# A change to a kernel

A Trainium2 kernel in raw Bass. Each change is traced through the code before it is run; then its result is given, and at the end why.

## The kernel

This version passes the check below. Parts that the changes do not touch are left out, as marked.

~~~python
import itertools
from contextlib import ExitStack
import concourse.bass as bass
from concourse import mybir
F32 = mybir.dt.float32
BF16 = mybir.dt.bfloat16
I32 = mybir.dt.int32
ALU = mybir.AluOpType
ACT = mybir.ActivationFunctionType
AX_X = mybir.AxisListType.X
D = 128
R = 125
T = 4
C = R * T
EPS = 1e-5
TINY = 1e-16
BIG = 1e30
SKIP = 1 << 20
# ... lines 19 to 24 stand in the diff
    def __init__(self, eng, sem):
        self.eng, self.sem, self.k = eng, sem, 0
    def step(self, ins):
        ins.then_inc(self.sem, 1)
        self.k += 1
        self.eng.wait_ge(self.sem, self.k)
def gnn_kernel(nc, x, src, dst, srcP, dstP, eattrT, etype3, etype8, eweight, ntype3, ntypeP, Wq, Wk, Wv, We, gate,
               bias0, W1T, b1, W2, b2, Wr, WeT, beT, WnT, bn, ident_d, out):
    N, E = x.shape[0], src.shape[0]
    NC, EC = N // C, E // C
# ... lines 35 to 38 left out
    NT = WeT.shape[1]
# ... lines 40 to 50 left out
    slot_d = nc.dram_tensor("slot_d", [N, 1], I32).ap()
    ctx = ExitStack()
    with ctx:
        def sb(name, shape, dt=F32):
            return ctx.enter_context(nc.sbuf_tensor(name, shape, dt))
        def sem(name):
            return ctx.enter_context(nc.semaphore(name))
        def two(make, name, *a):
            return [make(f"{name}{i}", *a) for i in range(2)]
# ... lines 60 to 80 left out
        src_all, dst_all, nxt_all, last_all = (sb(n, [R, EC, T], I32) for n in ("src_all", "dst_all", "nxt_all", "last_all"))
# ... lines 82 to 87 left out
        fill = sb("fill", [R, N // R], I32)
        eid = sb("eid", [R, EC, T], I32)
        slot_all, ntd_all = sb("slot_all", [R, EC, T], I32), sb("ntd_all", [R, EC, T], I32)
# ... lines 91 to 98 stand in the diff
        G = 8
        bst = two(sb, "bst", [R, G * T, 6])
        msum, mdif, ve, seed, rst, nmr, tmp = (two(sb, n, [R, G * T]) for n in
                                                   ("msum", "mdif", "ve", "seed", "rst", "nmr", "tmp"))
        xs, xd = [sb(f"xs{i}", [R, T, D]) for i in range(3)], two(sb, "xd", [R, T, D])
        st, dt = sb("st", [D, R, T]), sb("dt", [D, R, T])
        stf, dtf = (a[:, :, :].rearrange("d p j -> d (p j)") for a in (st, dt))
        ea = two(sb, "ea", [ED + 1, C])
        same = two(sb, "same", [D, C])
        aux = two(sb, "aux", [D, C])
        rel = two(sb, "rel", [D, C], I32)
        off = two(sb, "off", [1, NT, C], BF16)
# ... lines 111 to 121 left out
        po = ctx.enter_context(nc.psum_tensor("po", [D, T * 512], F32))
        pa, pb, pc = (ctx.enter_context(nc.psum_tensor(n, [D, 512], F32)) for n in ("pa", "pb", "pc"))
        bank = [pt, None, None, None, None, pa, pb, pc]
        s_w, s_idx, s_slotrow, s_prep, s_scr, s_pe0, s_bp, s_const = map(
            sem, ("s_w", "s_idx", "s_slotrow", "s_prep", "s_scr", "s_pe0", "s_bp", "s_const"))
        s_fill, s_rdeg, s_rd, s_hs, s_last, s_turned, s_carry, s_before = map(
            sem, ("s_fill", "s_rdeg", "s_rd", "s_hs", "s_last", "s_turned", "s_carry", "s_before"))
        s_xin, s_res = two(sem, "s_xin"), two(sem, "s_res")
        s_read = sem("s_read")
        s_y0, s_ln, s_x1, s_x3, s_out = map(sem, ("s_y0", "s_ln", "s_x1", "s_x3", "s_out"))
        s_tx, s_xt, s_z, s_tr, s_rt = map(sem, ("s_tx", "s_xt", "s_z", "s_tr", "s_rt"))
        s_var, s_seed, s_logs = map(sem, ("s_var", "s_seed", "s_logs"))
        s_chain = sem("s_chain")
        SINGLE = ("tS tD eS eD eL pA pB pR vA vE vL eX nS nD nF yb eN", "tS tD eS eD pR vA nS nD rd",
                  "tS eS pM pR vA vM nD", "tS tD eS eD pM pR vA eX vN nD rd")
        PAIRS = ("aux g stS stD sc", "ld aux g gi stS stD", "ld aux rl g gi stD", "ld aux g sc")
        ph = [{**{k: sem(f"layer{n}_{k}") for k in SINGLE[n].split()},
               **{k: two(sem, f"layer{n}_{k}_") for k in PAIRS[n].split()}} for n in range(4)]
        def counted(chunk, per):
            return ((chunk // 2) + 1) * per
# ... lines 142 to 150 stand in the diff
        @block.sync
        def _(sp):
            pm = lambda a: a.rearrange("(p t) -> p t", t=PM)
            sp.wait_ge(s_const, 1)
            sp.dma_start(src_all[:, :, :], srcP).then_inc(s_idx, 16)
# ... lines 156 to 171 left out
            def load_dense(d):
                sp.wait_ge(s_y0, at(d - 1))
                sp.dma_start(flat(xin[d % 2]), x_c[d]).then_inc(s_xin[d % 2], 16)
            def store_dense(d):
                sp.wait_ge(s_out, d + 1)
                sp.dma_start(out_c[d], flat(res[d % 2])).then_inc(s_res[d % 2], 16)
# ... lines 178 to 188 left out
            sp.dma_start(slot_d.rearrange("(p t) o -> p (t o)", p=R), fill[:, :]).then_inc(s_slotrow, 16)
# ... lines 190 to 192 left out
            def features0(c):
                b, q = c % 2, ph[0]
                sp.wait_ge(q["pA"], at(c - 1))
                sp.wait_ge(q["vE"], at(c - 1))
                sp.dma_start(ea[b][0:ED, :], eattrT[:, cols(c)]).then_inc(q["aux"][b], 16)
                sp.dma_start(ea[b][ED:ED + 1, :], eweight[0:1, cols(c)]).then_inc(q["aux"][b], 16)
                sp.dma_start(aux[b][:, :], to_all(start_d, c)).then_inc(q["aux"][b], 16)
            def store_sources0(c):
                b, q = c % 2, ph[0]
                sp.wait_ge(q["nS"], c + 1)
                sp.dma_start(rows(s_rows[0])[c], flat(so[b])).then_inc(q["stS"][b], 16)
            def store_targets0(c):
                b, q = c % 2, ph[0]
                sp.wait_ge(q["nD"], c + 1)
                sp.dma_start(rows(d_rows[0])[c], flat(do[b])).then_inc(q["stD"][b], 16)
            features0(0)
# ... lines 209 to 215 stand in the diff
                    sp.wait_ge(s_rd, 1)
                    sp.dma_start(row(rdeg_d), rdeg_p[:, :]).then_inc(s_rdeg, 16)
                if c >= 1:
                    store_sources0(c - 1)
                if c >= 2:
                    store_targets0(c - 2)
# ... lines 222 to 232 stand in the diff
                    if p < 2:
                        sp.wait_ge(ph[p]["stS"][b], (1 + p) * 16 * n)
                    sp.wait_ge(ph[p]["stD"][b], 16 * n)
            def rows1(c):
                b, q = c % 2, ph[1]
                sp.wait_ge(q["g"][b], (c // 2) * (16 * T))
                if c >= 3:
                    sp.wait_ge(s_ln, chain_of(block_of(1, c - 3)) + 1)
                sp.dma_start(flat(xs[c % 3]), rows(s_rows[0])[c]).then_inc(q["ld"][b], 16)
            def targets1(c):
                b, q = c % 2, ph[1]
                if c >= 2:
                    sp.wait_ge(s_ln, chain_of(block_of(1, c - 2)) + 1)
                sp.dma_start(flat(xd[b]), rows(d_rows[0])[c]).then_inc(q["aux"][b], 16)
                sp.dma_start(same[b][:, :], to_all(same_d, c)).then_inc(q["aux"][b], 16)
                sp.dma_start(aux[b][:, :], to_all(rdeg_d, c)).then_inc(q["aux"][b], 16)
            def store1(c):
                b, q = c % 2, ph[1]
                sp.wait_ge(q["nS"], c + 1)
                sp.dma_start(rows(s_rows[1])[c], flat(so[b])).then_inc(q["stS"][b], 16)
                sp.dma_start(rows(s_rows[2])[c], flat(so3[b])).then_inc(q["stS"][b], 16)
                sp.wait_ge(q["nD"], c + 1)
                sp.dma_start(rows(d_rows[1])[c], flat(do[b])).then_inc(q["stD"][b], 16)
            stored(0)
            sp.wait_ge(s_rdeg, 16)
            rows1(0)
            targets1(0)
# ... lines 260 to 274 stand in the diff
                sp.dma_start(flat(xs[b]), rows(s_rows[1])[c]).then_inc(q["ld"][b], 16)
            def relations2(c):
                b, q = c % 2, ph[2]
                sp.wait_ge(q["vM"], at((c - 1) * REL))
                sp.dma_start(rel[b][:, :], to_all(etype8, c)).then_inc(q["rl"][b], 16)
            def targets2(c):
                b, q = c % 2, ph[2]
                if c >= 2:
                    sp.wait_ge(s_ln, chain_of(block_of(2, c - 2)) + 1)
                sp.dma_start(flat(xd[b]), rows(d_rows[1])[c]).then_inc(q["aux"][b], 16)
                sp.dma_start(same[b][:, :], to_all(same_d, c)).then_inc(q["aux"][b], 16)
            def store2(c):
                b, q = c % 2, ph[2]
                sp.wait_ge(q["nD"], c + 1)
                sp.dma_start(rows(d_rows[2])[c], flat(do[b])).then_inc(q["stD"][b], 16)
# ... lines 290 to 292 left out
            targets2(0)
            sources2(1)
            relations2(1)
# ... lines 296 to 314 stand in the diff
                sp.wait_ge(q["tS"], at(c - 1))
                sp.wait_ge(q["pM"], at((c - 1) * NT))
                sp.dma_start(flat(xs[b]), rows(s_rows[2])[c]).then_inc(q["ld"][b], 16)
                sp.dma_start(off[b][:, :, :], off_d[:, cols(c)][None]).then_inc(q["ld"][b], 16)
            def targets3(c):
                b, q = c % 2, ph[3]
                sp.wait_ge(q["rd"], at(c - 1))
                sp.dma_start(flat(xd[b]), rows(d_rows[2])[c]).then_inc(q["aux"][b], 16)
                sp.dma_start(same[b][:, :], to_all(same_d, c)).then_inc(q["aux"][b], 16)
# ... lines 324 to 336 left out
        of_type = lambda t: slots[:, :, t, :]
        of_z = slots[:, :, NT, :]
        by_tile = lambda k: k[:, 0:C].rearrange("d (j p) -> d j p", j=T)
        bias_rows = bias_bc[:, :].unsqueeze(1).broadcast_to([R, T, D])
        @block.gpsimd
        def _(pool):
# ... lines 343 to 349 left out
            def gather(to, table, index, bound):
                return nc.gpsimd.indirect_dma_start(
                    out=to, out_offset=None, in_=table,
                    in_offset=bass.IndirectOffsetOnAxis(ap=index, axis=0),
                    bounds_check=bound, oob_is_err=False)
            def scatter(table, index, of):
# ... lines 356 to 365 stand in the diff
                gather(xd[b][:, j, :], x, dst_all[:, c, j:j + 1], N - 1).then_inc(q["g"][b], 16)
            def edge_bias(c):
                b, q = c % 2, ph[0]
                pool.wait_ge(q["g"][b], counted(c, 32 * T))
                pool.wait_ge(q["nS"], at(c - 1))
                pool.wait_ge(q["nF"], at(c - 1))
                nc.gpsimd.tensor_tensor(ysb[b][:, :, :], xs[b][:, :, :], bias_rows, ALU.add)
                nc.gpsimd.tensor_tensor(xdb[b][:, :, :], xd[b][:, :, :], bias_rows, ALU.add).then_inc(q["yb"], 1)
            def marks0(c):
                q = ph[0]
                for j in range(T):
                    scatter(slot_d, last_all[:, c, j:j + 1], eid[:, c, j:j + 1]).then_inc(q["sc"][c % 2], 16)
            pool.wait_ge(s_const, 2)
            pool.wait_ge(s_idx, 96)
# ... lines 380 to 387 stand in the diff
            pool.wait_ge(s_prep, 2)
# ... lines 389 to 410 stand in the diff
                for j in range(T):
                    gather(slot_all[:, c, j:j + 1], slot_d, src_all[:, c, j:j + 1], N - 1).then_inc(ph[1]["gi"][c % 2], 16)
            def rows1(c):
                b, q = c % 2, ph[1]
                pool.wait_ge(q["gi"][b], counted(c, 16 * T))
# ... lines 416 to 433 stand in the diff
                for j in range(T):
                    gather(xs[b][:, j, :], d_rows[p - 1], slot_all[:, c, j:j + 1], E - 1).then_inc(q["g"][b], 16)
            def types2(c):
                for j in range(T):
                    gather(ntd_all[:, c, j:j + 1], ntype3, dst_all[:, c, j:j + 1], N - 1).then_inc(ph[2]["gi"][c % 2], 16)
            landed(2)
# ... lines 440 to 447 stand in the diff
            def results3(c):
                b, q = c % 2, ph[3]
                if c == 0:
                    for k in range(2):
                        pool.wait_ge(s_res[k], 16 * (NC // 2))
                pool.wait_ge(q["nD"], c + 1)
                for j in range(T):
                    scatter(out, last_all[:, c, j:j + 1], do[b][:, j, :]).then_inc(q["sc"][b], 16)
# ... lines 456 to 458 left out
            for c in range(EC):
                if there(c + 2):
# ... lines 461 to 464 left out
            for b in range(2):
                pool.wait_ge(ph[3]["sc"][b], 16 * T * ((EC + 1 - b) // 2))
        @block.vector
        def _(dve):
# ... lines 469 to 481 left out
            V.tensor_scalar(start_p[:, :], same_p[:, :], -1.0, BIG, ALU.add, ALU.mult).then_inc(s_prep, 1)
# ... lines 483 to 506 left out
            for part, p in ((bhi, 0), (bmid, 32), (blo, 64)):
                V.tensor_copy(ball[p:p + 1, :, :], part[p:p + 1, :, :])
                last = V.tensor_copy(bedge[p:p + 1, :, :], part[p:p + 1, NT:NT + 1, :].broadcast_to([1, T, D]))
            last.then_inc(s_bp, 1)
# ... lines 511 to 516 left out
            V.scalar_tensor_tensor(out=last_all[:, :, :], in0=more_all[:, :, :], scalar=float(SKIP), in1=dst_all[:, :, :],
                                   op0=ALU.mult, op1=ALU.add).then_inc(s_prep, 1)
# ... lines 519 to 524 left out
            def stats(y, s, g):
                for j in range(T):
                    last = V.bn_stats(bst[s][:, g * T + j, :], y[:, j, :])
                return last
            def variances(s, n, twice):
                g, both = slice(0, n * T), twice * T
                b_, ms, md, v, q = (a[s] for a in (bst, msum, mdif, ve, tmp))
                V.tensor_tensor(md[:, g], b_[:, g, 1], b_[:, g, 4], ALU.subtract)
                V.tensor_tensor(ms[:, g], b_[:, g, 1], b_[:, g, 4], ALU.add)
                step(V.tensor_tensor(v[:, g], b_[:, g, 2], b_[:, g, 5], ALU.add))
                step(V.scalar_tensor_tensor(out=q[:, g], in0=md[:, g], scalar=D / 4.0, in1=md[:, g], op0=ALU.mult, op1=ALU.mult))
                step(V.tensor_tensor(v[:, g], v[:, g], q[:, g], ALU.add))
                if twice:
                    last = V.tensor_scalar(v[:, 0:both], v[:, 0:both], 1.0 + EPS, D * EPS * EPS, ALU.mult, ALU.add)
                if n > twice:
                    last = V.tensor_scalar(v[:, both:n * T], v[:, both:n * T], D * EPS, None, ALU.add)
                last.then_inc(s_var, 1)
            seeds = itertools.count(1)
            def scales(s, n, done):
                g = slice(0, n * T)
                ms, v, e, r, t, m = (a[s] for a in (msum, ve, seed, rst, tmp, nmr))
                dve.wait_ge(s_seed, next(seeds))
                step(V.scalar_tensor_tensor(out=t[:, g], in0=e[:, g], scalar=-0.5 * ROOT, in1=e[:, g], op0=ALU.mult, op1=ALU.mult))
                step(V.tensor_tensor(t[:, g], t[:, g], v[:, g], ALU.mult))
                step(V.scalar_tensor_tensor(out=r[:, g], in0=t[:, g], scalar=1.5 * ROOT, in1=e[:, g], op0=ALU.add, op1=ALU.mult))
                V.scalar_tensor_tensor(out=m[:, g], in0=ms[:, g], scalar=-0.5, in1=r[:, g],
                                       op0=ALU.mult, op1=ALU.mult).then_inc(done, 1)
            def read(d):
                second, third = (0 <= d - k < NC for k in (LAG, 2 * LAG))
                m = d - 2 * LAG
# ... lines 555 to 568 stand in the diff
                last.then_inc(s_read, 1)
                dve.wait_ge(s_read, d + 1)
# ... lines 571 to 583 stand in the diff
            def scores(c):
                b, q = c % 2, ph[0]
                dve.wait_ge(q["eL"], c + 1)
                dve.wait_ge(q["aux"][b], counted(c, 48))
                V.tensor_tensor(score, score, pc[:, 0:C], ALU.max).then_inc(q["vL"], 1)
                dve.wait_ge(q["vL"], c + 1)
                step(scan(run, 0, aux[b][:, :], score, ALU.add, ALU.max))
                step(V.tensor_tensor(wb, run[:, 0, 0:C], aux[b][:, :], ALU.add))
# ... lines 592 to 599 left out
            def value_sums(c):
# ... lines 601 to 603 left out
                scan(run, 1, wb, wc, ALU.mult, ALU.add, on_from(run, 1)).then_inc(q["vA"], 1)
            def target_rows0(c, s):
                b, q = c % 2, ph[0]
                dve.wait_ge(q["pR"], c + 1)
                dve.wait_ge(q["yb"], c + 1)
                dve.wait_ge(q["nD"], c)
                dve.wait_ge(q["eN"], c + 1)
                step(V.reciprocal(den[:, :], den[:, :]))
                step(V.tensor_tensor(yd[:, :, :].rearrange("p j (h k) -> p (j h) k", h=H),
                                     pb[0:R, 0:T * D].rearrange("p (g k) -> p g k", k=HC),
                                     den[:, :].unsqueeze(2).broadcast_to([R, T * H, HC]), ALU.mult))
                V.tensor_tensor(yd[:, :, :], yd[:, :, :], xdb[b][:, :, :], ALU.add).then_inc(q["nF"], 1)
                dve.wait_ge(q["nF"], c + 1)
                return stats(yd, s, 7)
            scores(0)
            for c in range(EC):
                s = chain_of(2 * c) % 2
                q = ph[0]
                read(2 * c)
                measure(2 * c, s, (4, 0, 2))
                dve.wait_ge(q["yb"], c + 1)
                stats(ysb[c % 2], s, 6)
                if c >= 1:
                    target_rows0(c - 1, s)
                read(2 * c + 1)
                step(measure(2 * c + 1, s, (5, 1, 3)))
                variances(s, 8, 2)
                weight_sums(c)
                scales(s, 8, s_ln)
# ... lines 633 to 641 stand in the diff
                dve.wait_ge(q["aux"][b], counted(c, 48))
                dve.wait_ge(q["pR"], c)
                step(scan(run, 0, same[b][:, :], stf, ALU.mult, ALU.add, on_from(run, 0)))
                V.tensor_tensor(aggf, run[:, 0, 1:C + 1], aux[b][:, :], ALU.mult).then_inc(q["vA"], 1)
            def edge_rows1(c, s):
# ... lines 647 to 650 left out
                V.scalar_tensor_tensor(out=ys[:, :, :], in0=flat_bank(pa), scalar=0.0, in1=xs[c % 3][:, :, :],
                                       op0=ALU.max, op1=ALU.add)
                V.scalar_tensor_tensor(out=yd[:, :, :], in0=flat_bank(pb), scalar=0.0, in1=xd[b][:, :, :],
                                       op0=ALU.max, op1=ALU.add).then_inc(q["rd"], 1)
                dve.wait_ge(q["rd"], c + 1)
                stats(ys, s, 4)
                last = stats(yd, s, 5)
                step(last)
# ... lines 659 to 661 left out
            for c in range(EC):
                d = block_of(1, c)
                s = chain_of(d) % 2
                read(d)
                measure(d, s, (3, 0, 2))
                step(edge_rows1(c, s))
                variances(s, 6, 2)
# ... lines 669 to 674 stand in the diff
                dve.wait_ge(q["rl"][b], counted(c, 16))
                dve.wait_ge(q["pM"], c * REL)
# ... lines 677 to 679 left out
            def target_rows2(c, s):
# ... lines 681 to 683 left out
                step(V.tensor_tensor(yd[:, :, :], xd[b][:, :, :], flat_bank(pa), ALU.add))
                return stats(yd, s, 3)
# ... lines 686 to 688 left out
            for c in range(EC):
                b, q = c % 2, ph[2]
                d = block_of(2, c)
                s = chain_of(d) % 2
                dve.wait_ge(q["aux"][b], counted(c, 32))
                dve.wait_ge(q["pM"], (c + 1) * REL)
                dve.wait_ge(q["pR"], c)
                scan(run, 0, same[b][:, :], pb[:, 0:C], ALU.mult, ALU.add, on_from(run, 0)).then_inc(q["vA"], 1)
                if there(c + 1):
                    masks(c + 1, range(EARLY, REL))
                read(d)
                measure(d, s, (2, 0, 1))
                step(target_rows2(c, s))
                variances(s, 4, 1)
# ... lines 703 to 714 stand in the diff
                dve.wait_ge(q["aux"][b], counted(c, 32))
                dve.wait_ge(q["pR"], at(c - 1))
                for t in range(NT):
                    dve.wait_ge(q["eX"], c * NT + (t + 1))
                    scan(m, t, same[b][:, :], masked[:, t, :], ALU.mult, ALU.add,
                         before[:, t, C:C + 1]).then_inc(q["vA"], 1)
            def updated_rows(c):
                b, q = c % 2, ph[3]
                dve.wait_ge(q["pR"], c + 1)
                step(V.copy_predicated(of_type(0), bc(ntd_all[:, c, :]), of_type(1)))
                step(V.copy_predicated(of_type(0), bc(ntd2_all[:, c, :]), of_type(2)))
                dve.wait_ge(q["nD"], c)
                V.scalar_tensor_tensor(out=yd[:, :, :], in0=xd[b][:, :, :], scalar=2.0, in1=of_type(0),
                                       op0=ALU.mult, op1=ALU.add).then_inc(q["rd"], 1)
                dve.wait_ge(q["rd"], c + 1)
                step(stats(yd, b, 0))
            for b in range(2):
                dve.wait_ge(ph[2]["gi"][b], 16 * T * ((EC + 1 - b) // 2))
# ... lines 733 to 735 left out
            dve.wait_ge(s_out, NC)
# ... lines 737 to 745 left out
        def _(act):
            A = nc.scalar.activation
            seeds = itertools.count(1)
            def normalize(to, y, s, g):
                for j in range(T):
                    k = g * T + j
                    last = A(to[:, j, :], y[:, j, :], ACT.Identity, scale=rst[s][:, k:k + 1], bias=nmr[s][:, k:k + 1])
                return last
            def first_roots(s, n):
                k = next(seeds)
                act.wait_ge(s_var, k)
                A(seed[s][:, 0:n * T], ve[s][:, 0:n * T], ACT.Ln).then_inc(s_logs, 1)
                act.wait_ge(s_logs, k)
                A(seed[s][:, 0:n * T], seed[s][:, 0:n * T], ACT.Exp, scale=-0.5).then_inc(s_seed, 1)
# ... lines 760 to 773 stand in the diff
                    A(rt[:, :, :], by_tile(pt), ACT.Relu).then_inc(s_rt, 1)
# ... lines 775 to 780 stand in the diff
                act.wait_ge(q["tS"], c + 1)
                A(natural(st), by_tile(bank[k]), ACT.Copy).then_inc(q["eS"], 1)
# ... lines 783 to 785 left out
                A(natural(to), by_tile(bank[k]), func).then_inc(q["eD"], 1)
            def front0(c):
# ... lines 788 to 793 stand in the diff
            def weights0(c):
                q = ph[0]
# ... lines 796 to 804 left out
            def source_rows0(c, s):
                b, q = c % 2, ph[0]
                act.wait_ge(q["stS"][b], (c // 2) * 16)
                normalize(so[b], ysb[b], s, 6).then_inc(q["nS"], 1)
            def target_rows0(c, s):
                b, q = c % 2, ph[0]
                act.wait_ge(q["stD"][b], (c // 2) * 16)
                normalize(do[b], yd, s, 7).then_inc(q["nD"], 1)
# ... lines 813 to 823 stand in the diff
                if c < EC - 1:
                    evacuate_dense(2 * c)
                    weights0(c + 1)
                rows_of(2 * c + 1, s, (5, 1))
                source_rows0(c, s)
                if c >= 1:
                    target_rows0(c - 1, s)
                results_of(2 * c, s, 2)
                results_of(2 * c + 1, s, 3)
                if c < EC - 1:
# ... lines 834 to 842 stand in the diff
                b, q = c % 2, ph[1]
                d = block_of(1, c)
                k = chain_of(d)
                evacuate_dense(d - 2)
                if there(c + 1):
                    evacuate_sources(c + 1, 1, 7)
                    evacuate_targets(c + 1, 1, 7, dt, ACT.Copy)
                first_roots(k % 2, 6)
                act.wait_ge(s_ln, k + 1)
                rows_of(d, k % 2, (3, 0))
                act.wait_ge(q["stS"][b], (c // 2) * 32)
                normalize(so[b], ys, k % 2, 4)
                normalize(so3[b], ys, k % 2, 1).then_inc(q["nS"], 1)
# ... lines 856 to 861 stand in the diff
            for c in range(EC):
                b, q = c % 2, ph[2]
                d = block_of(2, c)
                k = chain_of(d)
                evacuate_dense(d - 2)
                if there(c + 2):
                    act.wait_ge(q["vM"], (c + 2) * REL)
                    evacuate_sources(c + 2, 2, 7)
                first_roots(k % 2, 4)
                act.wait_ge(s_ln, k + 1)
                rows_of(d, k % 2, (2, 0))
# ... lines 873 to 885 stand in the diff
                for t in range(NT):
                    act.wait_ge(q["pM"], c * NT + (t + 1))
                    act.wait_ge(q["vA"], at((c - 1) * NT + (t + 1)))
# ... lines 889 to 891 left out
            def results3(c):
                b, q = c % 2, ph[3]
                act.wait_ge(q["vN"], c + 1)
                act.wait_ge(q["sc"][b], (c // 2) * (16 * T))
                normalize(do[b], yd, b, 0).then_inc(q["nD"], 1)
# ... lines 897 to 908 left out
        def _(pe):
            mm = nc.tensor.matmul
            def turn(to, rows_):
                for j in range(T):
                    last = nc.tensor.transpose(tile_of(to, j), rows_[:, j, :], ident[0:R, 0:R])
# ... lines 914 to 919 left out
            def types(left, k, stop=True):
                for j in range(T):
                    last = mm(po[0:R, j * 512:j * 512 + NT * D], left(j), wnt[:, k, :, :].rearrange("k t d -> k (t d)"), start=False, stop=stop, skip_group_check=True)
                return last
            def product(to, left, right, stop=True):
                for j in range(T):
                    last = mm(to[0:R, j * D:(j + 1) * D], left(j), right, start=False, stop=stop and j == T - 1, skip_group_check=True)
# ... lines 927 to 931 left out
            for a in range(2):
                for k in range(2):
                    last = mm(po[:, a * D:(a + 1) * D], w1t[:, k, a * D:(a + 1) * D], w2[:, k, :], start=k == 0, stop=k == 1)
            last.then_inc(s_pe0, 1)
# ... lines 936 to 943 left out
            def dense_turns(d):
                first, second = (0 <= d - k < NC for k in (0, LAG))
                if second:
                    pe.wait_ge(s_x3, d - 2)
                    pe.wait_ge(s_xt, min(d, NC))
                    turn(pt, x3[(d - LAG) % 4]).then_inc(s_tr, 1)
                if first:
                    pe.wait_ge(s_x1, d + 1)
                    if second:
                        pe.wait_ge(s_rt, d - 2)
                    else:
                        pe.wait_ge(s_xt, d)
                    turn(pt, x1[d % 4]).then_inc(s_tx, 1)
            def dense_products(d):
                first, second = (0 <= d - k < NC for k in (0, LAG))
                if first or second:
                    pe.wait_ge(s_read, d + 3)
                    biased_slots(NT + 1)
                if second:
                    pe.wait_ge(s_rt, d - 2)
                    last = types(lambda j: rt[:, j, :], 0)
                if first:
                    pe.wait_ge(s_xt, d + 1)
                    for j in range(T):
                        last = mm(po[0:R, j * 512 + NT * D:(j + 1) * 512], xt[:, j, :], wab[:, 0, :], start=False, stop=True, skip_group_check=True)
                if first or second:
                    last.then_inc(s_z, 1)
            def front0(c):
                b, q = c % 2, ph[0]
                pe.wait_ge(q["g"][b], counted(c, 32 * T))
                pe.wait_ge(s_xt, at(2 * c - 2))
# ... lines 975 to 978 left out
                pe.wait_ge(q["aux"][b], counted(c, 48))
                pe.wait_ge(q["vL"], c)
                pe.wait_ge(q["eN"], at(c - 1))
# ... lines 982 to 990 left out
            def back0(c):
# ... lines 992 to 997 left out
                for j in range(T):
                    to = pc[0:R, C + j * H:C + (j + 1) * H] if j < T - 1 else pa[0:R, C:C + H]
                    last = mm(to, run_tile(run, 2, j), headsel[:, :], start=True, stop=True)
                last.then_inc(q["pR"], 1)
# ... lines 1002 to 1015 left out
            def turns1(c):
                b, q = c % 2, ph[1]
                pe.wait_ge(q["g"][b], counted(c, 16 * T))
                pe.wait_ge(q["aux"][b], counted(c, 48))
# ... lines 1020 to 1023 left out
            def products1(c):
                q = ph[1]
                pe.wait_ge(q["rd"], c)
                pe.wait_ge(q["eS"], c + 1)
                biased(pa)
                product(pa, lambda j: st[:, :, j], wab[:, 0, :])
# ... lines 1030 to 1035 stand in the diff
            products1(0)
            for c in range(EC):
                q = ph[1]
                pe.wait_ge(q["vA"], c + 1)
                product(pb, lambda j: agg[:, :, j], wab[:, 1, :]).then_inc(q["pR"], 1)
                d = block_of(1, c)
                dense_turns(d - 2)
                if there(c + 1):
                    turns1(c + 1)
                dense_products(d - 2)
                if there(c + 1):
                    products1(c + 1)
            def turns2(c):
                b, q = c % 2, ph[2]
                pe.wait_ge(q["g"][b], counted(c, 16 * T))
                pe.wait_ge(q["eS"], c)
                turn(pc, xs[b]).then_inc(q["tS"], 1)
            def relations2(c):
                q = ph[2]
                pe.wait_ge(q["vA"], c)
# ... lines 1056 to 1061 stand in the diff
            turns2(1)
            for c in range(EC):
                q = ph[2]
                pe.wait_ge(q["vA"], c + 1)
                pe.wait_ge(s_ln, chain_of(block_of(2, c) - 1) + 1)
                for j in range(T):
                    last = nc.tensor.transpose(pa[0:R, j * D:(j + 1) * D], run_tile(run, 0, j), ident[:, :])
                last.then_inc(q["pR"], 1)
                d = block_of(2, c)
                dense_turns(d - 2)
                if there(c + 1):
                    relations2(c + 1)
# ... lines 1074 to 1080 stand in the diff
                b, q = c % 2, ph[3]
                pe.wait_ge(q["g"][b], counted(c, 16 * T))
                pe.wait_ge(q["ld"][b], counted(c, 32))
# ... lines 1084 to 1086 left out
                for t in range(NT):
                    pe.wait_ge(q["eX"], at((c - 1) * NT + t + 1))
                    mm(bank[5 + t][:, 0:C], ones_bf[0:1, :], off[b][0:1, t, :], start=True, stop=False)
                    mm(bank[5 + t][:, 0:C], wet[:, t, :], stf, start=False, stop=True).then_inc(q["pM"], 1)
            def targets(c):
                b, q = c % 2, ph[3]
                pe.wait_ge(q["aux"][b], counted(c, 32))
                pe.wait_ge(q["eS"], c + 1)
                turn(pt, xd[b]).then_inc(q["tD"], 1)
            pe.wait_ge(s_rt, NC)
            pe.wait_ge(s_read, NC + 2 * LAG)
            messages(0)
            targets(0)
            for c in range(EC):
# ... lines 1101 to 1110 left out
                for k in range(NT):
                    pe.wait_ge(q["vA"], c * NT + (k + 1))
                    last = types(lambda j: run_tile(sums, k, j), 1 + k, stop=k == NT - 1)
                last.then_inc(q["pR"], 1)
# ... lines 1115 to 1143 left out
~~~

## The check

Each version is built for the chip and then run in the instruction-level simulator with its race detector on. The run must end, and the outputs must be finite and agree with the reference within bounds. A version can fail by a data race, a semaphore race, a deadlock, NaN or inf, wrong values, a read of memory that it has not written, or a refusal by the build. The simulator fills memory that was never written with NaN and refuses most reads of bytes that still belong to an earlier tile.

## Change 1, to the kernel above

~~~diff
--- before.py
+++ after.py
@@ -19,6 +19,7 @@
 ROOT = float(D) ** 0.5
 LAG = 3
 EARLY = 2
+GAP = 2
 def at(count):
     return max(count, 0)
 class Chain:
@@ -91,8 +92,7 @@
         xin = two(sb, "xin", [R, T, D])
         nt_all, nt2_all = sb("nt_all", [R, NC, T], I32), sb("nt2_all", [R, NC, T], I32)
         ntd2_all = sb("ntd2_all", [R, EC, T], I32)
-        y0, x1, x3 = ([sb(f"{n}_{i}", [R, T, D]) for i in range(4)] for n in ("y0", "x1", "x3"))
-        y1, sel = two(sb, "y1_", [R, T, D]), two(sb, "sel", [R, T, D])
+        y0, x1, x3, y1, sel = ([sb(f"{n}_{i}", [R, T, D]) for i in range(4)] for n in ("y0", "x1", "x3", "y1", "sel"))
         xt = sb("xt", [D, T, R])
         rt = sb("rt", [D, T, R])
         res = two(sb, "res", [R, T, D])
@@ -142,9 +142,9 @@
         def there(c):
             return c < EC
         def block_of(p, c):
-            return 2 * EC + c if p == 1 else 3 * EC + c
+            return 2 * EC + GAP + c if p == 1 else 3 * EC + 2 * GAP + c
         def chain_of(d):
-            return d // 2 if d < 2 * EC else EC + 1 + (d - 2 * EC)
+            return d // 2 if d < 2 * EC else d - EC
         NLOADS = 15 + NT
         run_tile = lambda m, k, j: m[:, k, 1:C + 1].rearrange("d (p j) -> d p j", j=T)[:, :, j]
         block = ctx.enter_context(nc.Block())
@@ -209,7 +209,6 @@
             features0(1)
             for c in range(EC):
                 load_dense(2 * c + 2)
-                load_dense(2 * c + 3)
                 if there(c + 2):
                     features0(c + 2)
                 if c == 2:
@@ -222,11 +221,16 @@
                 for d in (2 * c - 8, 2 * c - 7):
                     if d >= 0:
                         store_dense(d)
+                load_dense(2 * c + 3)
             store_sources0(EC - 1)
             store_targets0(EC - 2)
             store_dense(2 * EC - 8)
             store_dense(2 * EC - 7)
+            load_dense(2 * EC + 2)
             store_targets0(EC - 1)
+            load_dense(2 * EC + 3)
+            for d in range(2 * EC, 2 * EC + GAP):
+                store_dense(d - 6)
             def stored(p):
                 for b in range(2):
                     n = (EC + 1 - b) // 2
@@ -260,15 +264,18 @@
             rows1(1)
             for c in range(EC):
                 d = block_of(1, c)
-                if there(c + 1):
-                    targets1(c + 1)
+                load_dense(d + 2)
                 if there(c + 2):
                     rows1(c + 2)
-                load_dense(d + 2)
+                if there(c + 1):
+                    targets1(c + 1)
                 if c >= 1:
                     store1(c - 1)
                     store_dense(d - 7)
             store1(EC - 1)
+            for d in range(block_of(1, EC - 1), block_of(1, EC - 1) + GAP):
+                load_dense(d + 3)
+                store_dense(d - 6)
             def sources2(c):
                 b, q = c % 2, ph[2]
                 sp.wait_ge(q["tS"], at(c - 1))
@@ -296,19 +303,19 @@
             sources2(2)
             for c in range(EC):
                 d = block_of(2, c)
-                if there(c + 1):
-                    targets2(c + 1)
                 if there(c + 3):
                     sources2(c + 3)
                 if d + 2 < NC:
                     load_dense(d + 2)
                 if there(c + 2):
                     relations2(c + 2)
+                if there(c + 1):
+                    targets2(c + 1)
                 if c >= 1:
                     store2(c - 1)
                 store_dense(d - 7)
             store2(EC - 1)
-            for d in range(NC - 7, NC):
+            for d in range(block_of(2, EC - 1) - 6, NC):
                 store_dense(d)
             def sources3(c):
                 b, q = c % 2, ph[3]
@@ -356,10 +363,6 @@
                 return nc.gpsimd.indirect_dma_start(
                     out=table, out_offset=bass.IndirectOffsetOnAxis(ap=index, axis=0),
                     in_=of, in_offset=None, bounds_check=N - 1, oob_is_err=False)
-            def add_bias(d):
-                pool.wait_ge(s_xin[d % 2], counted(d, 16))
-                pool.wait_ge(s_x1, at(d - 3))
-                nc.gpsimd.tensor_tensor(y0[d % 4][:, :, :], xin[d % 2][:, :, :], bias_rows, ALU.add).then_inc(s_y0, 1)
             def rows0(c, j):
                 b, q = c % 2, ph[0]
                 gather(xs[b][:, j, :], x, src_all[:, c, j:j + 1], N - 1).then_inc(q["g"][b], 16)
@@ -380,8 +383,6 @@
             for j in range(T):
                 rows0(0, j)
             pool.wait_ge(s_w, 16 * NLOADS)
-            add_bias(0)
-            add_bias(1)
             for j in range(T):
                 rows0(1, j)
             pool.wait_ge(s_slotrow, 16)
@@ -389,22 +390,15 @@
             for c in range(EC):
                 q = ph[0]
                 edge_bias(c)
-                add_bias(2 * c + 2)
                 if there(c + 2):
                     pool.wait_ge(q["yb"], c + 1)
                     pool.wait_ge(q["tD"], c + 1)
-                    for j in range(T // 2):
-                        rows0(c + 2, j)
-                add_bias(2 * c + 3)
-                if there(c + 2):
-                    for j in range(T // 2, T):
+                    for j in range(T):
                         rows0(c + 2, j)
                 marks0(c)
             def landed(p):
                 for b in range(2):
                     n = (EC + 1 - b) // 2
-                    if p == 1:
-                        pool.wait_ge(ph[0]["sc"][b], 16 * T * n)
                     pool.wait_ge(ph[p - 1]["stD"][b], 16 * n)
                     pool.wait_ge(ph[p - 1]["g"][b], (32 if p == 1 else 16) * T * n)
             def slots1(c):
@@ -416,18 +410,18 @@
                 pool.wait_ge(q["ld"][b], counted(c, 16))
                 for j in range(T):
                     gather(xs[c % 3][:, j, :], d_rows[0], slot_all[:, c, j:j + 1], E - 1).then_inc(q["g"][b], 16)
+            for b in range(2):
+                pool.wait_ge(ph[0]["sc"][b], 16 * T * ((EC + 1 - b) // 2))
+            for c in range(4):
+                slots1(c)
             landed(1)
-            slots1(0)
             rows1(0)
-            slots1(1)
-            slots1(2)
             rows1(1)
             for c in range(EC):
-                add_bias(block_of(1, c) + 2)
                 if there(c + 2):
                     rows1(c + 2)
-                if there(c + 3):
-                    slots1(c + 3)
+                if there(c + 4):
+                    slots1(c + 4)
             def updated(p, c):
                 b, q = c % 2, ph[p]
                 pool.wait_ge(q["ld"][b], counted(c, 16 if p == 2 else 32))
@@ -440,8 +434,6 @@
             updated(2, 0)
             updated(2, 1)
             for c in range(EC):
-                if block_of(2, c) + 2 < NC:
-                    add_bias(block_of(2, c) + 2)
                 if there(c + 2):
                     updated(2, c + 2)
                 types2(c)
@@ -555,14 +547,14 @@
                 if second or third:
                     dve.wait_ge(s_z, d - 2)
                 if second:
-                    dve.wait_ge(s_x3, at(d - 4))
-                    last = V.scalar_tensor_tensor(out=y1[(d - LAG) % 2][:, :, :], in0=of_z, scalar=0.0,
+                    dve.wait_ge(s_x3, at(d - 6))
+                    last = V.scalar_tensor_tensor(out=y1[(d - LAG) % 4][:, :, :], in0=of_z, scalar=0.0,
                                                   in1=x1[(d - LAG) % 4][:, :, :], op0=ALU.max, op1=ALU.add)
                 if third:
                     step(V.copy_predicated(of_type(0), bc(nt_all[:, m, :]), of_type(1)))
                     step(V.copy_predicated(of_type(0), bc(nt2_all[:, m, :]), of_type(2)))
-                    dve.wait_ge(s_out, at(m - 1))
-                    last = V.scalar_tensor_tensor(out=sel[m % 2][:, :, :], in0=x3[m % 4][:, :, :], scalar=2.0, in1=of_type(0),
+                    dve.wait_ge(s_out, at(m - 3))
+                    last = V.scalar_tensor_tensor(out=sel[m % 4][:, :, :], in0=x3[m % 4][:, :, :], scalar=2.0, in1=of_type(0),
                                                   op0=ALU.mult, op1=ALU.add)
                 elif not second:
                     last = V.memset(before_p[0:1, 0:1], 0.0)
@@ -571,13 +563,22 @@
             def measure(d, s, groups):
                 first, second, third = groups
                 if 0 <= d < NC:
+                    dve.wait_ge(s_xin[d % 2], counted(d, 16))
+                    dve.wait_ge(s_x1, at(d - 3))
+                    V.tensor_tensor(y0[d % 4][:, :, :], xin[d % 2][:, :, :], bias_rows, ALU.add).then_inc(s_y0, 1)
                     dve.wait_ge(s_y0, d + 1)
                     last = stats(y0[d % 4], s, first)
                 if 0 <= d - LAG < NC:
-                    last = stats(y1[(d - LAG) % 2], s, second)
+                    last = stats(y1[(d - LAG) % 4], s, second)
                 if 0 <= d - 2 * LAG < NC:
-                    last = stats(sel[(d - 2 * LAG) % 2], s, third)
+                    last = stats(sel[(d - 2 * LAG) % 4], s, third)
                 return last
+            def only_dense(d):
+                s = chain_of(d) % 2
+                read(d)
+                step(measure(d, s, (2, 0, 1)))
+                variances(s, 4, 1)
+                scales(s, 4, s_ln)
             def scan(m, k, data0, data1, op0, op1, start=None):
                 return V.tensor_tensor_scan(m[:, k, 1:C + 1], data0, data1, m[:, k, 0:1] if start is None else start, op0, op1)
             on_from = lambda m, k: m[:, k, C:C + 1]
@@ -633,9 +634,15 @@
                 value_sums(c)
                 if there(c + 1):
                     scores(c + 1)
-            step(target_rows0(EC - 1, EC % 2))
-            variances(EC % 2, 8, 2)
-            scales(EC % 2, 8, s_ln)
+            for d in range(2 * EC, 2 * EC + GAP):
+                s = chain_of(d) % 2
+                read(d)
+                last = measure(d, s, (4, 0, 2))
+                if d == 2 * EC:
+                    last = target_rows0(EC - 1, s)
+                step(last)
+                variances(s, 8, 2)
+                scales(s, 8, s_ln)
             def source_sums1(c):
                 b, q = c % 2, ph[1]
                 dve.wait_ge(q["eS"], c + 1)
@@ -669,6 +676,8 @@
                 if there(c + 1):
                     source_sums1(c + 1)
                 scales(s, 6, s_ln)
+            for d in range(block_of(1, EC), block_of(1, EC) + GAP):
+                only_dense(d)
             def masks(c, relations):
                 b, q = c % 2, ph[2]
                 dve.wait_ge(q["eS"], c + 1)
@@ -703,12 +712,8 @@
                 if there(c + 2):
                     masks(c + 2, range(EARLY))
                 scales(s, 4, s_ln)
-            for d in range(NC, NC + 2 * LAG):
-                s = chain_of(d) % 2
-                read(d)
-                step(measure(d, s, (2, 0, 1)))
-                variances(s, 4, 1)
-                scales(s, 4, s_ln)
+            for d in range(block_of(2, EC), NC + 2 * LAG):
+                only_dense(d)
             def message_sums(c):
                 b, q = c % 2, ph[3]
                 m, before = (run, run2) if b == 0 else (run2, run)
@@ -760,14 +765,14 @@
             def rows_of(d, s, groups):
                 first, second = groups
                 if 0 <= d - LAG < NC:
-                    normalize(x3[(d - LAG) % 4], y1[(d - LAG) % 2], s, second).then_inc(s_x3, 1)
+                    normalize(x3[(d - LAG) % 4], y1[(d - LAG) % 4], s, second).then_inc(s_x3, 1)
                 if 0 <= d < NC:
                     normalize(x1[d % 4], y0[d % 4], s, first).then_inc(s_x1, 1)
             def results_of(d, s, third):
                 m = d - 2 * LAG
                 if 0 <= m < NC:
                     act.wait_ge(s_res[m % 2], (m // 2) * 16)
-                    normalize(res[m % 2], sel[m % 2], s, third).then_inc(s_out, 1)
+                    normalize(res[m % 2], sel[m % 4], s, third).then_inc(s_out, 1)
             def evacuate_dense(d):
                 if 0 <= d - LAG < NC:
                     act.wait_ge(s_tr, d - 2)
@@ -775,6 +780,13 @@
                 if 0 <= d < NC:
                     act.wait_ge(s_tx, d + 1)
                     A(xt[:, :, :], by_tile(pt), ACT.Copy).then_inc(s_xt, 1)
+            def only_dense(d):
+                k = chain_of(d)
+                evacuate_dense(d - 2)
+                first_roots(k % 2, 4)
+                act.wait_ge(s_ln, k + 1)
+                rows_of(d, k % 2, (2, 0))
+                results_of(d, k % 2, 1)
             natural = lambda a: a[:, :, :].rearrange("d p j -> d j p")
             def evacuate_sources(c, p, k):
                 q = ph[p]
@@ -788,6 +800,8 @@
                 q = ph[0]
                 evacuate_sources(c, 0, 0)
                 evacuate_targets(c, 0, 0, dt, ACT.Copy)
+            def slopes0(c):
+                q = ph[0]
                 act.wait_ge(q["pA"], c + 1)
                 act.wait_ge(q["vE"], c)
                 A(score, pc[:, 0:C], ACT.Copy, scale=0.2).then_inc(q["eL"], 1)
@@ -813,11 +827,14 @@
             nc.scalar.preload_act_table_set("natural_log_exp_and_others")
             act.wait_ge(s_w, 16 * NLOADS)
             front0(0)
+            slopes0(0)
             weights0(0)
             front0(1)
             for c in range(EC):
                 s = chain_of(2 * c) % 2
                 first_roots(s, 8)
+                if there(c + 1):
+                    slopes0(c + 1)
                 act.wait_ge(s_ln, c + 1)
                 rows_of(2 * c, s, (4, 0))
                 sums0(c)
@@ -834,9 +851,15 @@
                     evacuate_dense(2 * c + 1)
                 if there(c + 2):
                     front0(c + 2)
-            first_roots(EC % 2, 8)
-            act.wait_ge(s_ln, EC + 1)
-            target_rows0(EC - 1, EC % 2)
+            for d in range(2 * EC, 2 * EC + GAP):
+                k = chain_of(d)
+                evacuate_dense(d - 2)
+                first_roots(k % 2, 8)
+                act.wait_ge(s_ln, k + 1)
+                if d == 2 * EC:
+                    target_rows0(EC - 1, k % 2)
+                rows_of(d, k % 2, (4, 0))
+                results_of(d, k % 2, 2)
             evacuate_sources(0, 1, 7)
             evacuate_targets(0, 1, 7, dt, ACT.Copy)
             for c in range(EC):
@@ -856,6 +879,8 @@
                 act.wait_ge(q["stD"][b], (c // 2) * 16)
                 normalize(do[b], yd, k % 2, 5).then_inc(q["nD"], 1)
                 results_of(d, k % 2, 2)
+            for d in range(block_of(1, EC), block_of(1, EC) + GAP):
+                only_dense(d)
             evacuate_sources(0, 2, 7)
             act.wait_ge(ph[2]["vM"], REL)
             evacuate_sources(1, 2, 7)
@@ -873,13 +898,8 @@
                 act.wait_ge(q["stD"][b], (c // 2) * 16)
                 normalize(do[b], yd, k % 2, 3).then_inc(q["nD"], 1)
                 results_of(d, k % 2, 1)
-            for d in range(NC, NC + 2 * LAG):
-                k = chain_of(d)
-                evacuate_dense(d - 2)
-                first_roots(k % 2, 4)
-                act.wait_ge(s_ln, k + 1)
-                rows_of(d, k % 2, (2, 0))
-                results_of(d, k % 2, 1)
+            for d in range(block_of(2, EC), NC + 2 * LAG):
+                only_dense(d)
             def messages3(c):
                 q = ph[3]
                 evacuate_sources(c, 3, 0)
@@ -1030,6 +1050,9 @@
                 pe.wait_ge(q["eD"], c + 1)
                 biased(pb)
                 product(pb, lambda j: dt[:, :, j], wab[:, 0, :], stop=False)
+            for d in range(2 * EC, 2 * EC + GAP):
+                dense_turns(d - 2)
+                dense_products(d - 2)
             pe.wait_ge(ph[0]["eN"], EC)
             pe.wait_ge(ph[0]["nF"], EC)
             turns1(0)
@@ -1056,6 +1079,9 @@
                 for r in range(REL):
                     pe.wait_ge(q["vM"], c * REL + (r + 1))
                     mm(pb[:, 0:C], wr[:, r, :], masked[:, r, :], start=r == 0, stop=r == REL - 1).then_inc(q["pM"], 1)
+            for d in range(block_of(1, EC), block_of(1, EC) + GAP):
+                dense_turns(d - 2)
+                dense_products(d - 2)
             pe.wait_ge(ph[1]["rd"], EC)
             turns2(0)
             relations2(0)
@@ -1074,7 +1100,7 @@
                 if there(c + 2):
                     turns2(c + 2)
                 dense_products(d - 2)
-            for d in range(NC, NC + 2 * LAG):
+            for d in range(block_of(2, EC), NC + 2 * LAG):
                 dense_turns(d - 2)
                 dense_products(d - 2)
             def messages(c):
~~~

### Trace

1. Hunks in order.
- `GAP = 2` is added.
- `y1`, `sel` grow from 2 to 4 buffers of [R, T, D] F32.
- `block_of` is shifted by GAP per phase. `chain_of` becomes `d - EC` for d ≥ 2·EC.
- sync: `load_dense(2c+3)` moves to the end of the trip; loads and `store_dense` are added after phases 0 and 1; loads are reordered in phases 1 and 2; the last store range changes.
- gpsimd: `add_bias` is removed (the `s_xin` and `s_x1` waits, and the `s_y0` increment); `slots1` is moved.
- vector: the bias add goes into `measure`; `only_dense` is added; buffers are taken modulo 4; gap loops are added.
- scalar: `only_dense`, `slopes0` split from `front0`, gap loops.
- tensor: gap loops of `dense_turns` and `dense_products`.

2. Space. Four more [125, 4, 128] F32 tiles take 4·2048 = 8192 bytes per partition. The total cannot be formed, because the declarations at 60 to 80 and 82 to 87 are left out.

3. Chain indices. Phase 0 pairs blocks: chains 0..EC-1 for d < 2EC. The first gap block, 2EC, has chain EC; 2EC+1 has EC+1. `block_of(1,0)` = 2EC+2 has EC+2. `block_of(1,EC)` = 3EC+2 starts the second gap, up to 3EC+3. `block_of(2,0)` = 3EC+4, chain 2EC+4. The tail starts at `block_of(2,EC)` = 4EC+4. From block 2EC on each block has one `variances` and one `scales`, so `s_ln` reaches chain+1 on each. First trip: chain EC waits for EC+1, the former value. No skip.

4. NC against EC. Old tail `range(NC, NC+6)` started where phase 2 ended, 4·EC, so old NC = 4·EC if the loops were contiguous. The new tail runs from 4EC+4 to NC+5 = 4EC+5: two blocks. The total of blocks, NC+6, is unchanged. NC − 1 = 4EC−1 = `block_of(2, EC-5)`. The dense helpers on the vector, scalar and tensor engines guard on d < NC, and `d + 2 < NC` guards phase 2 loads. Should the phase 1 and gap loads be guarded? Last gap load is block_of(1,EC-1)+1+3 = 3EC+1+4 = 3EC+5, which needs NC > 3EC+5, so EC ≥ 6. From `if c == 2` and `2 * EC - 8` EC is at least 4; E is not printed. EC is probably large: E/C.

5. Loads, for one load per block in order. Phase 0: `load_dense(2c+2)` then `(2c+3)`, with 0 and 1 in omitted lines. Through c = EC-1 that gives 2EC+1. Then 2EC+2, 2EC+3. Phase 1: d+2 = 2EC+4+c up to 3EC+3. Gap: d = 3EC+1, 3EC+2 gives 3EC+4, 3EC+5. Phase 2: d+2 = 3EC+6+c. Contiguous; the count is complete.

6. Stores. Phase 0 trips store 2c-8, 2c-7 to 2EC-9. Then 2EC-8, 2EC-7. Gap: d-6 gives 2EC-6, 2EC-5. Phase 1, c ≥ 1: d-7 = 2EC+2+c-7 from 2EC-4 to 3EC-6. Gap: d from 3EC+1, d-6 = 3EC-5, 3EC-4. Phase 2: d-7 = 3EC-3+c up to 4EC-4. Tail range: `block_of(2, EC-1) - 6` = 3EC+4+EC-1-6 = 4EC-3 to NC-1. Complete, once each.

7. `load_dense(d)` waits `s_y0 >= d-1`, that is y0 of block d-2 done, which frees xin[d%2]. Increment is now on the vector engine in `measure(d-2)`. Could sync and vector block each other? In phase 0 trip c, `load_dense(2c+2)` waits for measure(2c), early in vector trip c. Before it, vector needs `read(2c)`, `s_xin`, and `s_x1 >= 2c-3`. `scores(c)` ran earlier, needing `features0(c)`, issued in sync trip c-2. Satisfied.
`load_dense(2c+3)` waits for measure(2c+1), after `target_rows0(c-1)` in vector trip c, which needs `yb` c+1, `pR` of c-1, `eN`, and `nD >= c-1`. Scalar's `target_rows0(c-2)` needs `stD`, `((c-2)//2)*16`: store of c-4, issued at sync trip c-2. Satisfied. Before that load, sync does `store_sources0(c-1)`, waiting `nS >= c`, from scalar trip c-1; `store_targets0(c-2)` waits `nD >= c-1`, scalar trip c-1; `store_dense(2c-7)` needs s_out 2c-6, from trip c-1 (results m = 2c-7 at block 2c-1). All are earlier than vector's measure(2c+1). `features0(c+2)` waits `vE >= c+1`, `pA >= c+1`. Where is `vE`? It is in omitted lines 592–599, in `weight_sums(c)` or `scores(c)`; its place was similar before, and sync did not gate vector trip c through it except by the moved load, which comes later. measure(2c+1) needs load 2c+1, issued at the end of sync trip c-1, so after `features0(c+1)`, `vE >= c`, reached before vector trip c. Satisfied.

8. Gap, phase 0 to 1. Sync: after the loop, `store_sources0(EC-1)`, `store_targets0(EC-2)` (`nD >= EC-1`, scalar trip EC-1), stores 2EC-8, 2EC-7 (s_out 2EC-6: results of block 2EC-1, m = 2EC-7; yes). `load_dense(2EC+2)` waits y0 of 2EC, by vector gap block 2EC. That needs xin of 2EC, loaded in trip EC-1. Then `store_targets0(EC-1)` waits `nD >= EC`: scalar gap block 2EC, `target_rows0(EC-1)`. Then load 2EC+3 waits measure(2EC+1). Its xin 2EC+1 was loaded at the end of trip EC-1. Stores 2EC-6 and 2EC-5 need s_out from gap blocks 2EC (m = 2EC-6) and 2EC+1. Satisfied.

9. Vector against scalar on y0 and x1. `measure(d)` waits `s_x1 >= d-3`: block d-4 normalized, which frees y0[d%4]. In phase 0, measure(2c+1) waits 2c-2, block 2c-3, scalar trip c-2. Fine. Reads of y0 by bn_stats follow the `s_y0 >= d+1` wait.

10. y1[(d-3)%4] overwrites block k-4's, k = d-3. Its reader is normalize x3 of k-4 = d-7, so `s_x3 >= d-6`. Matches `at(d - 6)`. sel[m%4] needs `s_out >= m-3`: matches. No deadlock by loosening. The x3 buffer: normalize to x3[k%4] overwrites x3 k-4, last read by `read` as x3[m], m = k-4 → block k-4+6 = k+2 = d-1, where d = k+3; scalar writes after s_ln of chain d, after read(d). Fine. Turn of x3 k-4 by PE happens at `dense_turns`(k-1); scalar evacuated it. Fine.

11. Scalar phase 0 gap, `evacuate_dense(d-2)`. Phase 0 loop evacuates 2c and 2c+1 only `if c < EC - 1`, so through 2EC-3. The gap then handles 2EC-2 and 2EC-1; phase 1 starts at d-2 = 2EC. Next gap 3EC, 3EC+1; phase 2 from 3EC+2. Contiguous.

12. PE gap: `dense_turns(2EC-2)`, `dense_products(2EC-2)`. Products wait `s_read >= d+3` = 2EC+1, i.e. read(2EC) done. Vector read(2EC) waits `s_z >= 2EC-2`, i.e. products of blocks 0..2EC-3. Consistent: block d reads the product d-3. The PE turn for 2EC-2 waits `s_x1 >= 2EC-1` and `s_x3 >= 2EC-4`, scalar trip EC-1 in rows_of(2EC-2), giving s_x1 = 2EC-1. Satisfied. Then turn for 2EC-1 likewise has s_x1 2EC.

13. Gap position on PE. The hunk follows `products1` and precedes the `eN`, `nF` waits; the last `back0(EC-1)`, giving pR, is inside an omitted stretch before. Vector gap 2EC needs pR of EC-1 in `target_rows0`, after read and measure. If PE's back0(EC-1) precedes the gap, PE needs nothing circular: products(2EC-2) waits read(2EC), before target_rows0. Products(2EC-1) waits read(2EC+1), after scales of chain EC, which needs scalar `first_roots`, after `evacuate_dense(2EC-2)`, from PE turns. Satisfied.

14. `slopes0` split. Scalar order formerly ran score inside `front0(c+2)` at the trip end; now slopes0(c+1) runs in trip c after first_roots(8). `first_roots` waits `s_var` of trip c, after `measure` and `target_rows0(c-1)`. Does vector variances(c) depend on `eL` of c+1? `scores(c+1)` is after scales at the end of vector trip c. No. `pA >= c+2` comes from PE front0(c+1), which waits `vL >= c+1` (the max in scores(c) done), `eN >= c`, and `s_xt >= 2c`. `evacuate_dense(2c-1)`, giving s_xt 2c, is in scalar trip c-1. eN of c-1 is in weights0 or sums0 there, in omitted lines; `s_ln` follows slopes0, so if PE orders front0(c+1) behind something needing scalar `sums0(c)`, there would be a cycle.

15. Follow that PE order. PE front0 raises `tS`, `tD` first, then `pA`; scalar `front0(c+2)` at trip c evacuates `eS`, `eD` for c+2. PE main loop is in 1002 to 1015, left out; `back0(c)` waits lie in 992 to 997. Before the change scalar `front0(c+2)` at the end of trip c already required `pA >= c+3` from PE before scalar trip c+1 began, hence before `sums0(c+1)`. After it, slopes0(c+2) stands later, in trip c+1 after first_roots, still before sums0(c+1). So every wait got later on scalar, never earlier, and it closes. `eL` for chunk c+2 is now later, consumed by scores(c+2) at vector trip c+1's end, after `scales`, which needs only s_seed issued before slopes0. Between, `weight_sums(c+1)` precedes scales; it waits scalar `weights0(c+1)`, trip c. `value_sums(c+1)` may wait on `sums0`, after slopes0 and after rows_of, which needs only s_ln. Closed.

16. `score` and `pc` hazards: slopes0 waits `vE >= c` and pA as before; score writers unchanged.

17. Does `dense_turns` pt share a bank? bank[0] = pt; bank 7 is pc. PE gap precedes `turns1(0)`; pt is freed by `s_xt` waits. `turns1(0)` targets 7, so pc, with eN/nF waits kept. In phase 3 pt is guarded by `s_rt >= NC`.

18. Phase 1: scalar `evacuate_sources(0,1,7)` now follows the gap loop; PE's turns1(0) also follows its gap. Vector `only_dense` after phase 1, scalar after phase 1, PE after phase 1: same order. Sync during gap 2: `store1(EC-1)` waits nS, nD EC from scalar phase 1. Loads d+3 = 3EC+4 waits measure(3EC+2): first only_dense, whose xin came from trip EC-1 of phase 1. Closed.

19. Phase 1 sync reorder: `load_dense(d+2)` waits measure(d); `rows1(c+2)` waits s_ln of block c-1 and `g`; `targets1(c+1)` waits s_ln of c-1. measure(d) at trip c precedes edge_rows1(c), needing targets c, issued trip c-1. `store1(c-1)` then needs nS c. `g[b] >= (c//2)*16T` for rows1(c+2): gathers of chunk c, pool rows1(c) awaiting `ld`, issued at c-2. Closed.

20. Pool: `slots1` 0..3 run after the `sc` waits, before `landed(1)`; `slots1(c+4)`, c+3 formerly. `gi` is counted by `counted(c,16T)` with parity, as before. rows1(c) waits `gi[b] >= (c//2+1)·64` while, for c = 0 and 1, chunk c+2 of the same parity may be in flight. Passing code: slots1(0), (1), (2), then rows1(1), and within the loop rows1(c+2) before slots1(c+3): when rows1(2) waits gi[0] ≥ 128, issued were 0, 1, 2 only; rows1(0) waited with only slots1(0) issued. Now chunks 0 and 2 both increment `gi[0]`, up to 128 with all eight gathers issued, before `rows1(0)` waits for 64. `landed(1)` waits on `sc`-free items only, `stD` and `g`, not `gi`. So 64 can be made of partial increments from both chunks. The same holds for `rows1(1)` on `gi[1]` (chunks 1 and 3). Later trips are exact: rows1(2) waits 128 with only 0 and 2 issued, as slots1(4) follows it.

21. Does anything order the gathers? The Trainium skill's DMA page says two DMAs in flight sharing a semaphore let a wait pass before the earlier one has landed, and that one engine or queue does not order completion. `rows1(0)` then uses `slot_all[:, 0, j:j+1]` as indices, perhaps unwritten. Nothing printed closes it.

22. Bias on vector: `bias_rows` views `bias_bc`, [R,T,D] broadcast, a legal second SBUF input, both starting at partition 0. Vector's wait for `s_w` lies in left-out lines (469 to 506), where `ball` and other parameters are prepared; not decided.

23. Weighing. Chain numbers, loads, stores, evacuations and buffer waits agree, and no cycle was found. The one fault is the `gi` wait: on every schedule, two chunks' increments are outstanding together at the waits of `rows1(0)` and `rows1(1)`, so different increments can meet them. The expected first failure is a semaphore race; a detector that takes one queue's gathers as completing in order would let it pass.

Verdict before the run: it fails with a semaphore race (chance of passing: 24 in 100).

### Result

The version failed with a semaphore race.

~~~text
SemaphoreRace: Pool (I-2561) waits for semaphore $177 layer1_gi_0 >= 64, which can be met by Pool (I-2510) (incremented it to 16), Pool (I-2513) (incremented it to 32), Pool (I-2516) (incremented it to 48), Pool (I-2519) (incremented it to 64) and also by Pool (I-2534) (incremented it to 80), Pool (I-2537) (incremented it to 96), Pool (I-2540) (incremented it to 112), Pool (I-2543) (incremented it to 128): on hardware the wait may pass after either.
~~~

## Trying a fix

Step 20 found it. The wait for 64 on `layer1_gi_0` is that of `rows1(0)`; increments 16 to 64 belong to `slots1(0)`, 80 to 128 to `slots1(2)`. The new `for c in range(4)` loop does likewise for `rows1(1)` on `gi[1]`, so one ordering wait per parity is needed.

~~~diff
--- before.py
+++ after.py
@@ -414,4 +414,6 @@
                 pool.wait_ge(ph[0]["sc"][b], 16 * T * ((EC + 1 - b) // 2))
             for c in range(4):
+                if c >= 2:
+                    pool.wait_ge(ph[1]["gi"][c % 2], counted(c - 2, 16 * T))
                 slots1(c)
             landed(1)
~~~

Chunks 2 and 3 are now issued only after chunks 0 and 1 have brought their semaphores to 64, so their increments come after those that `rows1(0)` and `rows1(1)` count. In the loop, `slots1(c + 4)` follows the wait of `rows1(c + 2)`. No count or space changes, and no cycle arises, since the new waits depend only on gathers already issued. A fault in later phases or left-out lines may still have been hidden by this one. Chance of passing: 77 in 100.

The patched version passed the check.

The run bears out the cause: ordering chunk 2 behind chunk 0, and chunk 3 behind chunk 1, removes the race, and no second fault shows. The patch cures it. It gives up having all four chunks' slot gathers in flight together before `landed(1)`; chunk 4 and later keep the distance of the change. The printed code shows no second place of this kind. The patched version was not run on a chip.

## Why change 1 failed

The rule that decides the case is in the Trainium skill's DMA page: DMAs in flight on one semaphore can fill its count for one another. An increment that a wait does not count is safe if it is ordered after the wait, or after the increments that the wait counted. In the passing kernel `rows1(0)` stood before `slots1(2)`, and `rows1(1)` before `slots1(3)`, so each wait protected itself.

On a chip. The skill page says two DMAs sharing a semaphore let a wait pass before the earlier one landed, seen on trn2 as stale reads. Here `slot_all` could feed unlanded indices to the row gather. Not run.

The trace in hindsight. Step 20 decided it, and step 21 named the skill rule. Steps 18 and 19 hold a false detail that does not touch the verdict. Step 18 says the `xin` of block 3EC+2 "came from trip EC-1 of phase 1"; `load_dense(d + 2)` with `block_of(1, c)` = 2EC+2+c loads it in trip EC-2, and trip EC-1 loads 3EC+3. Step 19 gives the wait of `rows1(c+2)` as `(c//2)*16T`; the code's `(c // 2) * (16 * T)` taken at c+2 is (c//2 + 1)·16T, which is what makes it cover the gathers of chunk c. Step 4's NC = 4·EC is inferred, not printed, but the stores of the kernel that passed bear it out: its phase 2 ends at block 4EC-8 and its tail starts at `NC - 7`. Steps 7, 13, 14, 15 and 22 rested on left-out lines. The first result settles the `gi` doubt; the patched version's pass settles, in the simulator, the vector bias add.

To carry over. When DMA issues are hoisted ahead of their waits, recount how many chunks sharing one semaphore are outstanding at each wait; a depth of four on two semaphores is safe if the later chunk of each pair is issued after a wait for the earlier one (the consumer's own wait will do), or if the wait counts the increments of both chunks; four semaphores, one for each chunk in flight, also serve.
